# A change to a kernel

A Trainium2 kernel in raw Bass. Each change is traced through the code before it is run; then its result is given, and at the end why.

## The inputs

From the reference program:

~~~python
kernel_name = 'mk_decoder_preln_d2_seqx_r8_9543f6'
~~~

The reference program's inputs, by name, type and shape:

~~~text
x: float32 [8, 128, 256]
ctx_2048: float32 [8, 128, 256]
itok_BxS_0_1023: int32 [8, 128]
L0_attn_w_query: float32 [256, 2048]
L0_attn_wkv_a: float32 [256, 128]
L0_attn_wkv_b: float32 [64, 3072]
L0_attn_kv_norm_w: float32 [64]
L0_attn_out_proj_w: float32 [2048, 256]
L0_xattn_W_kvc: float32 [256, 64]
L0_xattn_W_dq: float32 [256, 96]
L0_xattn_W_uq: float32 [96, 2048]
L0_xattn_W_qr: float32 [96, 1024]
L0_xattn_W_uk: float32 [64, 2048]
L0_xattn_W_kr: float32 [64, 64]
L0_xattn_W_uv: float32 [64, 2048]
L0_xattn_W_o: float32 [2048, 256]
L0_ffn_gate_w: float32 [32, 256]
L0_ffn_gate_b: float32 [32]
L0_ffn_w_gate: float32 [32, 256, 128]
L0_ffn_b_gate: float32 [32, 128]
L0_ffn_w_up: float32 [32, 256, 128]
L0_ffn_b_up: float32 [32, 128]
L0_ffn_w_down: float32 [32, 128, 256]
L0_ffn_b_down: float32 [32, 256]
L1_attn_norm_w: float32 [256]
L1_attn_in_proj_w: float32 [1024, 256]
L1_attn_conv_w: float32 [512, 1, 4]
L1_attn_conv_b: float32 [512]
L1_attn_x_proj_w: float32 [33, 512]
L1_attn_dt_w: float32 [512, 1]
L1_attn_dt_b: float32 [512]
L1_attn_A_log: float32 [512, 16]
L1_attn_D_param: float32 [512]
L1_attn_out_proj_w: float32 [256, 512]
L1_xattn_w: float32 [256]
L1_xattn_u: float32 [256]
L1_ffn_w1: float32 [1024, 256]
L1_ffn_w2: float32 [256, 1024]
~~~

## The kernel

This version passes the check below. Parts that the changes do not touch are left out, as marked.

~~~python
import concourse.bass as bass
from concourse import mybir
from contextlib import ExitStack
fp32 = mybir.dt.float32
bf16 = mybir.dt.bfloat16
i32 = mybir.dt.int32
u32 = mybir.dt.uint32
ALU = mybir.AluOpType
ACT = mybir.ActivationFunctionType
AX = mybir.AxisListType
P = 128
NB = 8
D = 256
DC = D // P
T = NB * P
H = 16
R = 64
# ... lines 18 to 20 left out
VH = 128
E = 32
TOPK = 4
I = 128
NBLK = 64
# ... lines 26 to 35 left out
class Chain:
    def __init__(self, eng, sem):
        self.eng, self.sem, self.base, self.n = eng, sem, 0, 0
    def mark(self, ins):
        ins.then_inc(self.sem, 1)
        self.n += 1
    def wait(self):
        self.eng.wait_ge(self.sem, self.base + self.n)
    def link(self, ins):
        self.mark(ins)
        self.wait()
    def enter(self, i, per):
        self.before, self.per = self.n, per
        self.base, self.n = self.n + i * per, 0
    def leave(self, rounds):
        assert self.n == self.per, (self.n, self.per)
        self.base, self.n = 0, self.before + rounds * self.per
def decoder(nc, a, out):
    ctx = ExitStack()
    with ctx:
        def sem(name):
            return nc.alloc_semaphore(name=name)
        WORDS = 53200
        arena = ctx.enter_context(nc.sbuf_tensor("arena", [P, WORDS], fp32))
        ps = ctx.enter_context(nc.psum_tensor("ps", [P, 8, 512], fp32))
# ... lines 61 to 63 left out
        def view(at, n, pat=None, dt=fp32, parts=P, **dims):
            assert at + n <= WORDS, (at, n)
            v = arena[0:parts, at:at + n]
            if dt is not fp32:
                v = v.bitcast(dt)
            return v.rearrange(pat, **dims) if pat else v
# ... lines 70 to 73 left out
        at = 6144
        ident = view(at, P); at += P
# ... lines 76 to 95 left out
        W0 = 9216
# ... lines 97 to 144 left out
        class Norm:
# ... lines 146 to 176 left out
            def pool(self, eng):
                for k, (first, end) in enumerate(self.parts):
                    some = slice(first, end)
                    eng.wait_ge(self.var_ready, end)
                    eng.tensor_scalar(var_eps[:, some], mv[:, some, 1], LN_EPS, None, ALU.add).then_inc(self.rstd_ready, 1)
                    eng.wait_ge(self.rstd_ready, 2 * k + 1)
                    eng.tensor_tensor(rstd[:, some], var_eps[:, some], neg_half.to_broadcast([P, end - first]),
                                      ALU.pow).then_inc(self.rstd_ready, 1)
# ... lines 185 to 190 left out
            def pe(self, eng, tiles=(0, NB)):
                for b in range(*tiles):
                    eng.wait_ge(self.h_ready, b + 1)
                    if b % 2 == 0 and b >= 4:
                        eng.wait_ge(self.hT_ready, b // 2 - 1)
                    for c in range(DC):
                        at = (b % 2) * D + c * P
                        t = eng.transpose(ps[:, self.banks[(b // 2) % 2], at:at + P], h[:, b, c * P:(c + 1) * P], ident)
                    if b % 2:
                        t.then_inc(self.hT_done, 1)
# ... lines 201 to 286 left out
        def loaded(eng, *names):
            for n in names:
                eng.wait_ge(loads[n][0], loads[n][1])
# ... lines 290 to 299 left out
        with nc.Block() as block:
# ... lines 301 to 353 left out
            def _(eng):
# ... lines 355 to 371 left out
                for b in range(NB):
                    eng.tensor_scalar(maskX[:, b, :], maskX[:, b, :], small[:, 16 + b:17 + b], None,
                                      ALU.subtract).then_inc(s_seg, 1)
                flat = maskX.rearrange("p b t -> p (b t)")
# ... lines 376 to 378 left out
                eng.tensor_scalar(late, flat, 0.0, NEG, ALU.is_gt, ALU.mult).then_inc(s_seg, 1)
                eng.wait_ge(s_seg, 2 + NB)
                eng.tensor_scalar(flat, flat, -8.0, NEG, ALU.is_lt, ALU.mult).then_inc(s_seg, 1)
                eng.wait_ge(s_seg, 3 + NB)
                eng.tensor_tensor(flat, flat, late, ALU.add).then_inc(s_seg, 1)
                for n in range(H):
                    L, p = (LX, n) if n < 8 else (LA, n - 8)
                    eng.wait_ge(vo_done, n + 1)
                    eng.tensor_copy(L["wvo"][R:P, p, :], ps[R:P, 2 + n % 2, D:2 * D]).then_inc(vo_odd, 1)
            @block.scalar
            def _(eng):
# ... lines 390 to 409 left out
                for n in range(H):
                    L, p = (LX, n) if n < 8 else (LA, n - 8)
                    eng.wait_ge(vo_done, n + 1)
                    eng.activation(L["wvo"][0:R, p, :], ps[0:R, 2 + n % 2, 0:D], ACT.Copy).then_inc(vo_even, 1)
# ... lines 414 to 485 left out
        def attention(tag, L, scale, mask, per_batch_mask, prefetch, norm, tail_pe, tail_act):
# ... lines 487 to 574 left out
            def dve_softmax(eng, b, g):
# ... lines 576 to 581 left out
                eng.tensor_tensor(sm[:, d], ps[:, psS + d, :].rearrange("p (h t) -> p h t", h=GH),
                                  m.unsqueeze(1).to_broadcast([P, GH, P]), ALU.add).then_inc(masked, 1)
# ... lines 584 to 586 left out
                eng.tensor_scalar(negm[:, d], mx[:, d], -scale, None, ALU.mult).then_inc(negm_ready, 1)
# ... lines 588 to 591 left out
            def dve_normalise(eng, b, g):
# ... lines 593 to 597 left out
                eng.tensor_tensor(un[:, d], ps[:, psU, 0:GH * R].rearrange("p (h r) -> p h r", h=GH),
                                  rinv[:, d].unsqueeze(2).to_broadcast([P, GH, R]), ALU.mult).then_inc(un_ready, 1)
            def dve_residual(eng, b):
                eng.wait_ge(o_done, 4 * b + 4)
                eng.tensor_tensor(x[:, bass.ds(b, 1), :].rearrange("p a f -> p (a f)"),
                                  x[:, bass.ds(b, 1), :].rearrange("p a f -> p (a f)"),
                                  ps[:, psO, 0:D], ALU.add).then_inc(res_ready, 1)
            def act_exp(eng, b, g):
# ... lines 606 to 610 left out
                for j in range(GH):
                    t = eng.activation(pr[:, d, j, :], sm[:, d, j, :], ACT.Exp, bias=negm[:, d, j:j + 1],
                                       scale=scale, accum_out=rsum[:, d, j:j + 1])
                t.then_inc(exp_done, 1)
            def act_probs(eng, b, g):
# ... lines 616 to 619 left out
                eng.activation(prT[:, d, :], ps[:, psT, :], ACT.Copy).then_inc(prT_ready, 1)
            def act_values(eng, b, g):
# ... lines 622 to 625 left out
                eng.activation(uT[:, d], ps[:, psV, 0:D].rearrange("p (a s) -> p a s", a=2),
                               ACT.Copy).then_inc(uT_ready, 1)
# ... lines 628 to 660 left out
                def _(eng):
                    EX = lambda b, g: act_exp(eng, b, g)
                    PT = lambda b, g: act_probs(eng, b, g)
                    UT = lambda b, g: act_values(eng, b, g)
                    pipeline(eng, NB, [(-2, UT), (0, PT), (1, EX)], [(0, EX)], [(2, UT), (3, UT)])
                    eng.wait_ge(q_done, 4 * NB)
                    for k in range(2):
                        norm.act(eng, pairs=(2 * k, 2 * k + 2))
                        tail_act(eng, k)
                @block.gpsimd
                def _(eng):
                    RO = lambda b, g: pool_rotate(eng, b, g)
                    pipeline(eng, NB, [(3, RO)], [(0, RO), (1, RO), (2, RO)], [])
                    norm.pool(eng)
                @block.sync
                def _(eng):
                    prefetch(eng)
        wgu = view(W0, 16384, "p (c e m) -> p c e m", c=DC, e=E)
# ... lines 679 to 693 left out
        def act_latents(eng, k):
            eng.wait_ge(qc_done, k + 1)
            eng.activation(LX["qc"][0:QC, k * 512:(k + 1) * 512], ps[0:QC, 2 + k, :], ACT.Copy).then_inc(qc_ready, 1)
# ... lines 697 to 702 left out
        def prefetch_down(eng):
# ... lines 704 to 706 left out
            for b in range(NB):
                eng.wait_ge(normM.h_ready, b + 1)
# ... lines 709 to 741 left out
        owner_i = view(o, NBLK, dt=i32); o += NBLK
# ... lines 743 to 760 left out
        with nc.Block() as block:
# ... lines 762 to 782 left out
            def _(eng):
# ... lines 784 to 795 left out
                eng.tensor_tensor(gw, top[:, :, 0:TOPK], top[:, :, 0:1].to_broadcast([P, NB, TOPK]),
                                  ALU.subtract).then_inc(neg_top, 1)
# ... lines 798 to 826 left out
                ch.mark(eng.tensor_tensor(at_blk, blk.unsqueeze(2).to_broadcast([P, NB * TOPK, NBLK]),
                                          iotaJ.unsqueeze(1).to_broadcast([P, NB * TOPK, NBLK]), ALU.is_equal))
# ... lines 829 to 833 left out
                for k in range(4):
                    ns = slice(8 * k, 8 * k + 8)
                    eng.tensor_tensor(at_pos[:, ns], slot[:, ns].unsqueeze(2).to_broadcast([P, 8, P]),
                                      iotaP.unsqueeze(1).to_broadcast([P, 8, P]), ALU.is_equal).then_inc(map_in, 1)
# ... lines 838 to 843 left out
                eng.tensor_tensor(gw, gw, gsum.unsqueeze(2).to_broadcast([P, NB, TOPK]), ALU.mult).then_inc(gw_ready, 1)
                eng.wait_ge(map_done, 2)
                eng.tensor_copy(owner_i[0:1, :], ps[0:1, 7, 0:NBLK]).then_inc(map_ready, 1)
                ch.link(eng.tensor_copy(tok_lo, ps[:, 6, 0:NBLK]))
                eng.scalar_tensor_tensor(tok_i[:, 0:NBLK], ps[:, 6, NBLK:2 * NBLK], float(P), tok_lo, ALU.mult,
# ... lines 849 to 851 left out
            def _(eng):
                eng.wait_ge(neg_top, 1)
                eng.activation(gw, gw, ACT.Exp).then_inc(w_exp, 1)
            @block.tensor
            def _(eng):
# ... lines 857 to 860 left out
                for n in range(NB * TOPK):
                    if n % 8 == 0:
                        eng.wait_ge(map_in, 1 + NB + n // 8 + 1)
                    t = eng.matmul(ps[:, 6, 0:2 * NBLK], at_pos[:, n], id_blk[:, :, n],
# ... lines 865 to 867 left out
                eng.matmul(ps[0:1, 7, 0:NBLK], owner, ident[:, 0:NBLK], start=True, stop=True).then_inc(map_done, 1)
# ... lines 869 to 871 left out
        wcur = view(o, 1024, "p (d c m) -> p d c m", d=2, c=DC); o += 1024
        gate = view(o, 256, "p (d m) -> p d m", d=2); o += 256
        sig = view(o, 256, "p (d m) -> p d m", d=2); o += 256
        up = view(o, 256, "p (d m) -> p d m", d=2); o += 256
        act_ = view(o, 256, "p (d m) -> p d m", d=2); o += 256
        yout = view(o, 1024, "p (u f) -> p u f", u=4); o += 1024
        spread = view(o, 256, "p (b e) -> p b e", b=NB); o += 256
# ... lines 879 to 885 stand in the diff
        wT_done, wT_ready = sem("gate_weightsT_done"), sem("gate_weightsT")
        def early(b, n, s):
            return isinstance(b, int) and s < n
        with nc.Block() as block:
            @block.gpsimd
            def _(eng):
                for s in range(NBLK):
                    u = s % 4
                    if s >= 4:
                        eng.wait_ge(xT_done, s - 3)
                    eng.indirect_dma_start(xin[:, u], None, hd,
                                           bass.IndirectOffsetOnAxis(ap=tok_i[:, s:s + 1].bitcast(u32), axis=0)
                                           ).then_inc(x_in[u], 16)
            @block.sync
            def _(eng):
                for s in range(NBLK):
                    u = s % 4
                    eng.wait_ge(y_ready, s + 1)
                    eng.dma_start(ys[s * P:(s + 1) * P, :], yout[:, u]).then_inc(y_out[u], 16)
                for u in range(4):
                    eng.wait_ge(y_out[u], 16 * (NBLK // 4))
            @block.tensor
            def _(eng):
                def turn(s):
                    d, u = s % 2, s % 4
                    eng.wait_ge(x_in[u], 16 * (s // 4) + 16)
                    if s >= 2:
                        eng.wait_ge(xT_ready, s - 1)
                    for c in range(DC):
                        t = eng.transpose(ps[:, d, c * P:(c + 1) * P], xin[:, u, c * P:(c + 1) * P], ident)
                    t.then_inc(xT_done, 1)
# ... lines 917 to 923 stand in the diff
                        for c in range(DC):
                            t = eng.matmul(ps[:, 2 + d, k * I:(k + 1) * I], wcur[:, d, c, k * I:(k + 1) * I],
                                           xinT[:, d, c, :], start=c == 0, stop=c == DC - 1)
                    t.then_inc(gu_done, 1)
                e_next, e_down = eng.alloc_register("e_next"), eng.alloc_register("e_down")
                def down(s):
                    d = s % 2
                    e = eng.snap(e_down, min_val=0, max_val=E - 1)
                    eng.wait_ge(act_ready, s + 1)
                    if s >= 2:
                        eng.wait_ge(y_ready, s - 1)
                    eng.matmul(ps[:, 6 + d, 0:D], act_[:, d], wdn[:, bass.ds(e, 1), :].rearrange("p a m -> p (a m)"),
                               start=True, stop=True).then_inc(dn_done, 1)
                loaded(eng, "wgu", "wdn")
                eng.reg_load(e_next, owner_i[0:1, 0:1])
                eng.wait_ge(spread_step, 2)
                for g in range(2):
                    t = eng.transpose(ps[:, 4, g * P:(g + 1) * P],
                                      spread[:, 4 * g:4 * g + 4].rearrange("p b e -> p (b e)"), ident)
                t.then_inc(wT_done, 1)
                turn(0)
                turn(1)
                gate_up(0)
# ... lines 947 to 959 stand in the diff
                    d = s % 2
                    eng.wait_ge(xT_done, s + 1)
                    if s >= 2:
                        eng.wait_ge(gu_done, s - 1)
                    eng.activation(xinT[:, d], ps[:, d, 0:D].rearrange("p (c t) -> p c t", c=DC),
                                   ACT.Copy).then_inc(xT_ready, 1)
                def sigmoid(s):
# ... lines 967 to 970 left out
                    eng.activation(sig[:, d], gate[:, d], ACT.Sigmoid, scale=1.702).then_inc(sig_ready, 1)
                def rows(s):
                    u = s % 4
                    eng.wait_ge(dn_done, s + 1)
# ... lines 975 to 987 stand in the diff
                    if s + 1 < NBLK:
                        sigmoid(s + 1)
            @block.vector
            def _(eng):
                e_w = [eng.alloc_register(f"e_w{k}") for k in range(3)]
                def owner_of(s):
                    return eng.snap(e_w[s % 3], min_val=0, max_val=E - 1)
                def weights(s):
# ... lines 996 to 1008 stand in the diff
                                      ALU.min).then_inc(up_ready, 1)
                def gated(s):
                    d = s % 2
                    eng.wait_ge(sig_ready, s + 1)
                    eng.tensor_tensor(gate[:, d], gate[:, d], sig[:, d], ALU.mult).then_inc(gs_ready, 1)
                    eng.wait_ge(gs_ready, s + 1)
                    if s >= 2:
                        eng.wait_ge(dn_done, s - 1)
                    eng.scalar_tensor_tensor(act_[:, d], up[:, d], -6.0, gate[:, d], ALU.max,
                                             ALU.mult).then_inc(act_ready, 1)
                loaded(eng, "wgu", "bias")
                eng.tensor_scalar(bias_gu[:, :, 1], bias_gu[:, :, 1], 1.0, None, ALU.add).then_inc(bias_step, 1)
                weights(0)
                eng.tensor_tensor(prod, pick, gw.rearrange("p b k -> p (b k)").unsqueeze(2).to_broadcast([P, NB * TOPK, E]),
                                  ALU.mult).then_inc(spread_step, 1)
                eng.wait_ge(spread_step, 1)
                eng.tensor_reduce(spread, prod.rearrange("p (b k) e -> p b e k", b=NB), AX.X, ALU.add).then_inc(spread_step, 1)
# ... lines 1026 to 1037 stand in the diff
        magnitude = view(W0 + 8192, 4096, "p (k m) -> p k m", k=2)
        s_comb, bias_done = sem("combine_step"), sem("down_bias_done")
        w1 = view(A0, 2048, "p (k m) -> p k m", k=DC)
        w2 = view(A0 + 2048, 2048, "p (k m) -> p k m", k=IC)
# ... lines 1042 to 1046 left out
        HALVES = ((0, NB // 2), (NB // 2, NB))
        normS = Norm("nS", HALVES, banks=(5, 7))
# ... lines 1049 to 1055 left out
        def scales_in(eng, ch, k):
            some = slice(*HALVES[k])
            eng.wait_ge(normS.var_ready, HALVES[k][1])
# ... lines 1059 to 1062 left out
        def scales_root(eng, k):
            some = slice(*HALVES[k])
            eng.wait_ge(roots_in, k + 1)
            eng.activation(roots[:, :, some], roots[:, :, some], ACT.Sqrt).then_inc(roots_ready, 1)
        def scales_out(eng, ch, k):
            some = slice(*HALVES[k])
# ... lines 1069 to 1071 left out
            for b in range(*HALVES[k]):
                eng.tensor_scalar(h[:, b, :], x[:, b, :], mv[:, b, 0:1], both[:, b:b + 1], ALU.subtract,
                                  ALU.mult).then_inc(normS.h_ready, 1)
# ... lines 1075 to 1080 left out
        with nc.Block() as block:
            @block.sync
            def _(eng):
                load(eng, "vecs", vecs[:, 0:98], a["M_vec"])
                load(eng, "w_in", w_in, a["M_in"])
                eng.wait_ge(gathered[3], 16 * TOPK)
                load(eng, "w1", w1, a["F_w1"])
                eng.wait_ge(gathered[4], 16 * TOPK)
                load(eng, "w2", w2, a["F_w2"])
            @block.scalar
            def _(eng):
                scales_root(eng, 0)
                loaded(eng, "vecs")
                normS.act(eng, nw, pairs=(0, 2))
                for k, w in enumerate((w1, w2)):
                    loaded(eng, f"w{k + 1}")
                    eng.activation(magnitude[:, k], w.rearrange("p k m -> p (k m)"), ACT.Abs,
                                   accum_out=wab[:, k:k + 1]).then_inc(wab_ready, 1)
# ... lines 1099 to 1114 left out
            def _(eng):
                for n in range(NB * TOPK):
                    eng.indirect_dma_start(yg[:, n, :], None, ys,
                                           bass.IndirectOffsetOnAxis(ap=slot_i[:, n:n + 1].bitcast(u32), axis=0)
                                           ).then_inc(gathered[n // TOPK], 16)
# ... lines 1120 to 1178 left out
        t8 = "p (b t) -> p b t"
# ... lines 1180 to 1183 left out
        with nc.Block() as block:
            @block.sync
            def _(eng):
                load(eng, "w_bc", w_bc[:, :, :], a["M_bc"])
                load(eng, "w_bc", w_dt, a["M_dt"])
                load(eng, "w_out", w_out, a["M_out"])
                eng.wait_ge(bcf_ready, 1)
                eng.dma_start(c_rows, bcf[2 * E + ST:3 * E]).then_inc(c_stored, 16)
            @block.gpsimd
            def _(eng):
                for k in range(CT):
                    eng.memset(padded[k][:, :, 0:PAD], 0.0).then_inc(pad_ready, 1)
                for k in range(1, KCONV):
                    eng.wait_ge(tap_ready, k + 1)
                    if k > 1:
                        eng.wait_ge(conv_pool, k - 1)
                    eng.tensor_tensor(taps[0], taps[0], taps[k], ALU.add).then_inc(conv_pool, 1)
                eng.wait_ge(dt_done, 1)
                for c in range(CT):
                    eng.tensor_scalar(diagD[:, c], ident, Dp[:, c:c + 1], None, ALU.mult).then_inc(diag_ready, 1)
            @block.tensor
            def _(eng):
# ... lines 1206 to 1237 left out
                for c in range(CT):
# ... lines 1239 to 1245 left out
                    for b in range(NB):
                        at = (b % 4) * P
# ... lines 1248 to 1250 left out
            def _(eng):
                scales_root(eng, 1)
                normS.act(eng, nw, pairs=(2, 4))
                for c in range(CT):
                    eng.wait_ge(in_done, c + 1)
                    r = 2 * c
                    eng.activation(padded[c][:, :, PAD:], ps[:, r:r + 2, :].rearrange("p k (b t) -> p (k b) t", b=4),
                                   ACT.Copy).then_inc(xi_ready, 1)
# ... lines 1259 to 1265 left out
                for k in range(KCONV):
                    w = 4 * (CT - 1) + k
                    eng.activation(taps[k].rearrange(t8, b=NB), padded[CT - 1][:, :, k:k + P], ACT.Copy,
                                   scale=cw[:, w:w + 1]).then_inc(tap_ready, 1)
# ... lines 1270 to 1279 left out
                eng.activation(negA, negA, ACT.Exp).then_inc(s_negA, 1)
                for c in range(CT):
# ... lines 1282 to 1284 left out
                    eng.activation(ez[c], ez[c], ACT.Exp, scale=-1.0).then_inc(s_actm, 1)
                for c in range(CT):
                    eng.wait_ge(s_actm, 2 * CT)
                    eng.activation(ez[c], ez[c], ACT.Ln, bias=1.0).then_inc(sp_ready, 1)
                for c in (2, 3):
                    gate_in(c)
                for c in range(CT):
                    eng.wait_ge(dtuT_done, c + 1)
                    r = DTUT_BANK[c]
                    eng.activation(dtuT[:, :, c, :], ps[:, r:r + 2, :].rearrange("p k (b m) -> p (k b) m", b=4),
                                   ACT.Copy).then_inc(dtuT_ready, 1)
# ... lines 1296 to 1355 left out
        dBuT_done, dA_ready, h_ready = sem("scan_dBuT"), sem("scan_dA"), sem("scan_h")
# ... lines 1357 to 1374 left out
        with nc.Block() as block:
            @block.sync
            def _(eng):
                eng.wait_ge(c_stored, 16)
                for i in range(2 * ST):
                    if i >= 4:
                        eng.wait_ge(hC_ready, 2 * (i - 4) + 2)
                    n = i % ST
                    eng.dma_start(Csb[i % 4], c_rows[n:n + 1, :].to_broadcast([P, T])).then_inc(c_in[i % 4], 16)
            @block.tensor
            def _(eng):
                def dBu_in(s):
                    if s >= 2:
                        eng.wait_ge(h_ready, s - 1)
# ... lines 1389 to 1397 left out
                    for b in range(NB):
                        at = (b % 4) * P
# ... lines 1400 to 1421 left out
                for s in range(SLOTS + 2):
                    if s + 1 < SLOTS:
                        dBu_in(s + 1)
                    if s == SLOTS:
                        loaded(eng, "w_out")
                        eng.wait_ge(y_gated, 2)
                        eng.wait_ge(h_ready, SLOTS)
# ... lines 1429 to 1433 left out
            def _(eng):
                def decay(s):
# ... lines 1436 to 1438 left out
                    else:
                        eng.wait_ge(h_ready, s - 3)
                    eng.activation(dA[s % 4].rearrange(t8, b=NB)[:, :, 1:P], dts[:, c].rearrange(t8, b=NB)[:, :, 1:P],
                                   ACT.Exp, scale=negA[:, ST * c + n:ST * c + n + 1]).then_inc(dA_ready, 1)
                def scaled(i, first, end):
# ... lines 1444 to 1448 left out
                    for b in range(first, end):
                        eng.activation(sT[:, j % 2, b, :], dtuT[:, b, 2 * cp:2 * cp + 2, :].rearrange("p c m -> p (c m)"),
                                       ACT.Copy, scale=B_tok[:, b, n:n + 1]).then_inc(sT_ready, 1)
# ... lines 1452 to 1457 left out
            def _(eng):
# ... lines 1459 to 1462 left out
                def scan(s):
# ... lines 1464 to 1470 left out
                    eng.tensor_tensor_scan(hst[s % 4], dA[s % 4], psD[s % 2].rearrange("p k m -> p (k m)"), 0.0,
                                           ALU.mult, ALU.add).then_inc(h_ready, 1)
# ... lines 1473 to 1484 left out
                eng.wait_ge(h_ready, SLOTS)
# ... lines 1486 to 1492 left out
            def _(eng):
                for u in range(4):
                    eng.memset(dA[u].rearrange(t8, b=NB)[:, :, 0:1], 0.0).then_inc(dA_zero, 1)
                for s in range(SLOTS - 1):
                    i = state(s)
                    eng.wait_ge(h_ready, s + 1)
                    eng.wait_ge(c_in[i % 4], 16 * (i // 4 + 1))
# ... lines 1500 to 1518 stand in the diff
                load(eng, "uw", wkv_u, a["W_u"])
                load(eng, "uw", wkv_w, a["W_w"])
                load(eng, "vT", vT, a["ctxT"])
            @block.tensor
            def _(eng):
                for b in range(NB):
# ... lines 1525 to 1533 stand in the diff
                        eng.tensor_tensor(x[:, b], x[:, b], ps[:, 4 + b % 4, 0:D], ALU.add).then_inc(op_ready, 1)
                    if b:
                        eng.wait_ge(op_ready, b)
                        normW.dve_stats(eng, b - 1)
                    if b == NB // 2:
# ... lines 1539 to 1653 stand in the diff
                    if b == NB // 2:
# ... lines 1655 to 1669 stand in the diff
        g1 = view(o, 2048, "p (d f) -> p d f", d=2); o += 2048
        g2 = view(o, 2048, "p (d f) -> p d f", d=2); o += 2048
        gq = view(o, 1024, "p (d f) -> p d f", dt=bf16, d=2); o += 1024
        gqT = view(o, 1024, "p (d k t) -> p d k t", dt=bf16, d=2, k=IC); o += 1024
# ... lines 1674 to 1691 left out
        def quantise(eng, ch, dst, src, tmp, r, sc):
            ch.link(eng.tensor_scalar(tmp, src, r, sc, ALU.mult, ALU.mult))
            ch.link(eng.tensor_scalar(tmp, tmp, MAGIC, MAGIC + 127.0, ALU.add, ALU.min))
            return eng.tensor_scalar(dst, tmp, -MAGIC, -128.0, ALU.add, ALU.max)
        with nc.Block() as block:
            @block.sync
            def _(eng):
                for b in range(NB):
                    eng.wait_ge(x_ready, b + 1)
                    eng.dma_start(out[:, b], x[:, b]).then_inc(stored, 16)
                eng.wait_ge(stored, 16 * NB)
            @block.gpsimd
            def _(eng):
                normF.pool_mean_square(eng, r1_ready, ss1)
                eng.tensor_scalar(ss1, ss1, 1e-24 / D, None, ALU.max).then_inc(r1_ready, 1)
                eng.wait_ge(r1_ready, 3)
                eng.tensor_tensor(r1, ss1, neg_half.to_broadcast([P, NB]), ALU.pow).then_inc(r1_ready, 1)
                for b in range(NB):
                    eng.wait_ge(ss2_ready, b + 1)
                    eng.tensor_scalar(ss2[:, b:b + 1], ss2[:, b:b + 1], 1e-24, 1.0 / INNER, ALU.max, ALU.mult).then_inc(r2_ready, 1)
                    eng.wait_ge(r2_ready, 2 * b + 1)
                    eng.tensor_tensor(r2[:, b:b + 1], ss2[:, b:b + 1], neg_half, ALU.pow).then_inc(r2_ready, 1)
            @block.vector
            def _(eng):
                ch = Chain(eng, s_f)
                eng.wait_ge(normF.h_ready, NB)
# ... lines 1718 to 1746 left out
            def _(eng):
                def turned(k):
                    (first, end), bank = TURNS[k]
                    eng.wait_ge(hqT_done, k + 1)
                    eng.activation(hqT[:, first:end], bank.rearrange("p (b k t) -> p b k t", k=DC, t=P),
                                   ACT.Copy).then_inc(hqT_ready, 1)
                def inner_turned(b):
# ... lines 1754 to 1756 left out
                    eng.activation(gqT[:, b % 2], psb[:, 6, :].rearrange("p (k t) -> p k t", k=IC),
                                   ACT.Copy).then_inc(gqT_ready, 1)
                turned(0)
                for b in range(NB):
                    d = b % 2
                    eng.wait_ge(up_done, b + 1)
                    eng.activation(g1[:, d], ps[:, 2 + 2 * d:4 + 2 * d, :].rearrange("p k m -> p (k m)"), ACT.Gelu,
                                   scale=f1[:, b:b + 1]).then_inc(g1_ready, 1)
# ... lines 1765 to 1776 left out
            def _(eng):
                def turn(k):
# ... lines 1779 to 1782 left out
                    for b in range(first, end):
                        for c in range(DC):
                            at = (b - first) * D + c * P
# ... lines 1786 to 1821 left out
def kernel(**inputs):
# ... lines 1823 to 1830 left out
    def chunked(w, parts=P):
# ... lines 1832 to 1853 left out
    vT = wkvb[:, :, R:].transpose(2, 1, 0)
# ... lines 1855 to 1857 left out
    kc, kp = kva[..., :R], kva[..., R:]
# ... lines 1859 to 1866 left out
    vT = g["L0_xattn_W_uv"].reshape(R, H, VH).transpose(2, 1, 0)
# ... lines 1868 to 1900 left out
~~~

## The check

Each version is built for the chip and then run in the instruction-level simulator with its race detector on. The run must end, and the outputs must be finite and agree with the reference within bounds. A version can fail by a data race, a semaphore race, a deadlock, NaN or inf, wrong values, a read of memory that it has not written, or a refusal by the build. The simulator fills memory that was never written with NaN and refuses most reads of bytes that still belong to an earlier tile.

## Change 1, to the kernel above

~~~diff
--- before.py
+++ after.py
@@ -879,7 +879,8 @@
         assert o <= 51104
         x_in = [sem(f"block_in{u}") for u in range(4)]
         y_out = [sem(f"block_out{u}") for u in range(4)]
-        xT_done, xT_ready, w_ready, gu_done = sem("xT_done"), sem("xT_ready"), sem("block_weights"), sem("gu_done")
+        xT_done, xT_ready, gu_done = sem("xT_done"), sem("xT_ready"), sem("gu_done")
+        wg_ready, wu_ready = sem("block_gate_weights"), sem("block_up_weights")
         gate_ready, up_ready, sig_ready = sem("gate_ready"), sem("up_ready"), sem("sig_ready")
         gs_ready, act_ready, dn_done, y_ready = sem("gs_ready"), sem("act_ready"), sem("dn_done"), sem("y_ready")
         bias_step, spread_step = sem("bias_step"), sem("spread_step")
@@ -917,7 +918,8 @@
                 def gate_up(s):
                     d = s % 2
                     eng.wait_ge(xT_ready, s + 1)
-                    eng.wait_ge(w_ready, s + 1)
+                    eng.wait_ge(wg_ready, s + 1)
+                    eng.wait_ge(wu_ready, s + 1)
                     if s >= 2:
                         eng.wait_ge(up_ready, s - 1)
                     for k in range(2):
@@ -947,13 +949,14 @@
                 for s in range(NBLK + 1):
                     if s + 2 < NBLK:
                         turn(s + 2)
+                    if s + 1 < NBLK:
+                        gate_up(s + 1)
                     if s >= 1:
                         down(s - 1)
                     if s < NBLK:
                         eng.reg_mov(e_down, e_next)
                     if s + 1 < NBLK:
                         eng.reg_load(e_next, owner_i[0:1, s + 1:s + 2])
-                        gate_up(s + 1)
             @block.scalar
             def _(eng):
                 def tokens(s):
@@ -975,13 +978,26 @@
                     if s >= 4:
                         eng.wait_ge(y_out[u], 16 * (s // 4))
                     eng.activation(yout[:, u], ps[:, 6 + s % 2, 0:D], ACT.Copy).then_inc(y_ready, 1)
+                e_a = eng.alloc_register("e_a")
+                def up_weights(s):
+                    eng.reg_load(e_a, owner_i[0:1, s:s + 1])
+                    if s >= 2:
+                        eng.wait_ge(gu_done, s - 1)
+                    e = eng.snap(e_a, min_val=0, max_val=E - 1)
+                    eng.activation(wcur[:, s % 2, :, I:2 * I],
+                                   wgu[:, :, bass.ds(e, 1), I:2 * I].rearrange("p c a m -> p c (a m)"),
+                                   ACT.Copy).then_inc(wu_ready, 1)
+                loaded(eng, "wgu")
+                up_weights(0)
                 eng.wait_ge(wT_done, 1)
                 eng.activation(weightT, ps[:, 4, 0:2 * P].rearrange("p (g t) -> p g t", g=2), ACT.Copy).then_inc(wT_ready, 1)
                 tokens(0)
+                up_weights(1)
                 tokens(1)
                 sigmoid(0)
                 for s in range(NBLK + 1):
                     if s + 2 < NBLK:
+                        up_weights(s + 2)
                         tokens(s + 2)
                     if s >= 1:
                         rows(s - 1)
@@ -996,13 +1012,14 @@
                     eng.reg_load(e_w[s % 3], owner_i[0:1, s:s + 1])
                     if s >= 2:
                         eng.wait_ge(gu_done, s - 1)
-                    eng.tensor_copy(wcur[:, s % 2], wgu[:, :, bass.ds(owner_of(s), 1), :].rearrange("p c a m -> p c (a m)")
-                                    ).then_inc(w_ready, 1)
+                    eng.tensor_copy(wcur[:, s % 2, :, 0:I],
+                                    wgu[:, :, bass.ds(owner_of(s), 1), 0:I].rearrange("p c a m -> p c (a m)")
+                                    ).then_inc(wg_ready, 1)
                 def limits(s):
                     d, e = s % 2, owner_of(s)
                     eng.wait_ge(gu_done, s + 1)
                     if s >= 2:
-                        eng.wait_ge(sig_ready, s - 1)
+                        eng.wait_ge(act_ready, s - 1)
                     eng.tensor_scalar(gate[:, d], ps[:, 2 + d, 0:I], bias_gu[:, bass.ds(e, 1), 0], 7.0, ALU.add,
                                       ALU.min).then_inc(gate_ready, 1)
                     eng.tensor_scalar(up[:, d], ps[:, 2 + d, I:2 * I], bias_gu[:, bass.ds(e, 1), 1], 8.0, ALU.add,
@@ -1026,12 +1043,12 @@
                 weights(1)
                 eng.wait_ge(bias_step, 1)
                 limits(0)
-                gated(0)
-                for s in range(NBLK - 1):
+                for s in range(NBLK):
                     if s + 2 < NBLK:
                         weights(s + 2)
-                    limits(s + 1)
-                    gated(s + 1)
+                    if s + 1 < NBLK:
+                        limits(s + 1)
+                    gated(s)
         first_layer.close()
         yg = view(W0, 8192, "p (n f) -> p n f", f=D)
         gathered = [sem(f"gathered{b}") for b in range(NB)]
@@ -1500,19 +1517,34 @@
                     if s >= 4:
                         eng.wait_ge(y_done, s - 3)
                     eng.tensor_tensor(hC[s % 4], hst[s % 4], Csb[i % 4], ALU.mult).then_inc(hC_ready, 1)
-        TP = P + 1
         o = W0
         vT = view(o, 2048, "p (c t) -> p c t", c=DC); o += 2048
         wkv_u = view(o, 2); o += 2
         wkv_w = view(o, 2); o += 2
-        names = ("kp", "wp", "op", "no", "a1", "e1", "a2", "e2", "ev", "pp", "qp", "num", "den", "tmp")
-        W = {n: [view(o + NB * TP * (2 * k + c), NB * TP, "p (b t) -> p b t", b=NB) for c in range(DC)]
-             for k, n in enumerate(names)}
-        o += NB * TP * 2 * len(names)
-        assert o <= 51104
-        flat = lambda v: v.rearrange("p b t -> p (b t)")
+        names = ("wp", "op", "sv", "sn", "zv", "zn", "ev", "tmp", "qp", "pp", "den", "num")
+        W = {}
+        for k, n in enumerate(names):
+            W[n] = []
+            for c in range(DC):
+                if o + T + 8 > W0 + 16384 and o < W0 + 20480:
+                    o = W0 + 20480
+                W[n].append(view(o, T + 8)); o += T + 8
+        assert o <= 51104, o
         op_done, op_ready = sem("out_proj_done"), sem("out_proj_added")
         normW = Norm("nW", parts=HALVES)
+        normF = Norm("nF", parts=HALVES)
+        kT_done, edges, o_ready = sem("wkv_kT"), sem("wkv_edges"), sem("wkv_max")
+        s_ready, z_ready2 = sem("wkv_s"), sem("wkv_z")
+        relu_step = sem("wkv_relu")
+        a2_ready, e2_ready, a1_ready, e1_ready = sem("wkv_a2"), sem("wkv_e2"), sem("wkv_a1"), sem("wkv_e1")
+        ev_ready, tmp_ready, s_w = sem("wkv_ev"), sem("wkv_e1v"), sem("wkv_step")
+        den_ready, num_ready, ln_ready, inv_ready = sem("den_ready"), sem("num_ready"), sem("ln_ready"), sem("inv_ready")
+        yw_ready, yT_done, xw_ready = sem("wkv_y"), sem("wkv_T_done"), sem("wkv_added")
+        BIG = 1.0e38
+        tb = "p (b t) -> p b t"
+        def two_banks(r):
+            return ps[:, r:r + 2, :].rearrange("p k m -> p (k m)")
+        K_BANK, A2_BANK, A1_BANK = (0, 2), (4, 0), (6, 2)
         with nc.Block() as block:
             @block.sync
             def _(eng):
@@ -1525,9 +1557,72 @@
                     if b >= 4:
                         eng.wait_ge(op_ready, b - 3)
                     out_project(eng, b, range(2 if b < 4 else 0, CT)).then_inc(op_done, 1)
-                normW.pe(eng)
+                for b in range(NB):
+                    eng.wait_ge(normW.h_ready, b + 1)
+                    for c in range(DC):
+                        at = (b % 4) * P
+                        t = eng.transpose(ps[:, K_BANK[c] + b // 4, at:at + P], h[:, b, c * P:(c + 1) * P], ident)
+                    t.then_inc(kT_done, 1)
+                for b in range(NB):
+                    if b == 0:
+                        eng.wait_ge(yw_ready, DC)
+                    if b >= 4:
+                        eng.wait_ge(xw_ready, b - 3)
+                    for c in range(DC):
+                        t = eng.transpose(ps[:, 4 + b % 4, c * P:(c + 1) * P], W["num"][c][:, b * P:(b + 1) * P], ident)
+                    t.then_inc(yT_done, 1)
+            @block.gpsimd
+            def _(eng):
+                loaded(eng, "uw")
+                for c in range(DC):
+                    eng.tensor_copy(W["wp"][c][:, 0:T], wkv_w[:, c:c + 1].to_broadcast([P, T])).then_inc(edges, 1)
+                for c in range(DC):
+                    for n, v in (("sv", -BIG), ("zv", BIG)):
+                        eng.memset(W[n][c][:, 0:T].rearrange(tb, b=NB)[:, :, 0:1], v).then_inc(edges, 1)
+                    for n in ("qp", "pp"):
+                        eng.memset(W[n][c][:, 0:1], 0.0).then_inc(edges, 1)
+                eng.wait_ge(edges, DC)
+                for c in range(DC):
+                    eng.memset(W["wp"][c][:, 0:T].rearrange(tb, b=NB)[:, :, 0:1], -BIG).then_inc(edges, 1)
+                normW.pool(eng)
+                loaded(eng, "vT")
+                for c in range(DC):
+                    eng.wait_ge(e2_ready, c + 1)
+                    eng.tensor_tensor(W["ev"][c][:, 0:T], W["sv"][c][:, 0:T], vT[:, c], ALU.mult).then_inc(ev_ready, 1)
+                    eng.wait_ge(e1_ready, c + 1)
+                    eng.tensor_tensor(W["tmp"][c][:, 0:T], W["zn"][c][:, 0:T], vT[:, c], ALU.mult).then_inc(tmp_ready, 1)
+                normF.pool(eng)
+            @block.scalar
+            def _(eng):
+                for c in range(DC):
+                    w = {n: W[n][c][:, 0:T] for n in names}
+                    r = 4 * c
+                    eng.wait_ge(s_ready, c + 1)
+                    eng.wait_ge(edges, 5 * DC)
+                    eng.activation(w["sn"], w["sv"], ACT.Relu, scale=-1.0).then_inc(relu_step, 1)
+                    eng.wait_ge(relu_step, r + 1)
+                    eng.activation(w["sv"], w["sv"], ACT.Relu).then_inc(relu_step, 1)
+                    eng.activation(two_banks(A2_BANK[c]), w["sn"], ACT.Exp, scale=-1.0).then_inc(a2_ready, 1)
+                    eng.wait_ge(relu_step, r + 2)
+                    eng.activation(w["sv"], w["sv"], ACT.Exp, scale=-1.0).then_inc(e2_ready, 1)
+                    eng.wait_ge(z_ready2, c + 1)
+                    eng.activation(w["zn"], w["zv"], ACT.Relu, scale=-1.0).then_inc(relu_step, 1)
+                    eng.wait_ge(relu_step, r + 3)
+                    eng.activation(w["zv"], w["zv"], ACT.Relu).then_inc(relu_step, 1)
+                    eng.activation(w["zn"], w["zn"], ACT.Exp, scale=-1.0).then_inc(e1_ready, 1)
+                    eng.wait_ge(relu_step, r + 4)
+                    if c:
+                        eng.wait_ge(z_ready2, DC)
+                    eng.activation(two_banks(A1_BANK[c]), w["zv"], ACT.Exp, scale=-1.0).then_inc(a1_ready, 1)
+                for c in range(DC):
+                    w = {n: W[n][c][:, 0:T] for n in names}
+                    eng.wait_ge(den_ready, c + 1)
+                    eng.activation(w["sn"], w["den"], ACT.Ln).then_inc(ln_ready, 1)
+                    eng.wait_ge(ln_ready, c + 1)
+                    eng.activation(w["sn"], w["sn"], ACT.Exp, scale=-1.0).then_inc(inv_ready, 1)
             @block.vector
             def _(eng):
+                ch = Chain(eng, s_w)
                 for b in range(NB + 1):
                     if b < NB:
                         eng.wait_ge(op_done, b + 1)
@@ -1539,115 +1634,47 @@
                         normW.dve_variance(eng, 0)
                 normW.dve_variance(eng, 1)
                 normW.dve(eng, True)
-            @block.gpsimd
-            def _(eng):
-                normW.pool(eng)
-            @block.scalar
-            def _(eng):
-                normW.act(eng, into=W["kp"])
-        normF = Norm("nF", parts=HALVES)
-        num_ready, den_ready, inv_ready = sem("num_ready"), sem("den_ready"), sem("inv_ready")
-        s_w, edges, yw_ready = sem("wkv_step"), sem("wkv_edges"), sem("wkv_y")
-        op_scanned, no_ready = sem("wkv_max"), sem("wkv_no")
-        pre = {n: sem("wkv_pre_" + n) for n in ("a2", "e2", "e1", "a1")}
-        ex = {n: sem("wkv_exp_" + n) for n in ("a2", "e2", "e1", "a1")}
-        ev_ready, tmp_ready = sem("wkv_ev"), sem("wkv_e1v")
-        yT_done, xw_ready = sem("wkv_T_done"), sem("wkv_added")
-        BIG = -1.0e38
-        with nc.Block() as block:
-            @block.gpsimd
-            def _(eng):
+                eng.wait_ge(kT_done, NB)
+                eng.wait_ge(edges, 6 * DC)
                 for c in range(DC):
-                    eng.memset(W["kp"][c][:, :, 0:1], BIG).then_inc(edges, 1)
+                    w = {n: W[n][c][:, 0:T] for n in names}
+                    b3 = {n: w[n].rearrange(tb, b=NB) for n in ("sv", "zv", "op")}
+                    k = two_banks(K_BANK[c])
+                    k3 = k.rearrange(tb, b=NB)
+                    u_, w_ = wkv_u[:, c:c + 1], wkv_w[:, c:c + 1]
+                    eng.tensor_tensor_scan(w["op"], w["wp"], k, -BIG, ALU.add, ALU.max).then_inc(o_ready, 1)
+                    eng.wait_ge(o_ready, c + 1)
+                    eng.scalar_tensor_tensor(b3["sv"][:, :, 1:], b3["op"][:, :, 0:P - 1], w_, k3[:, :, 1:], ALU.add,
+                                             ALU.subtract).then_inc(s_ready, 1)
+                    eng.scalar_tensor_tensor(b3["zv"][:, :, 1:], k3[:, :, 1:], u_, b3["op"][:, :, 0:P - 1], ALU.add,
+                                             ALU.subtract).then_inc(z_ready2, 1)
                 for c in range(DC):
-                    for n in ("a2", "e2", "ev"):
-                        eng.memset(W[n][c][:, :, 0:1], 0.0).then_inc(edges, 1)
-                def exponents(c):
-                    w = {n: W[n][c] for n in names}
-                    eng.wait_ge(op_scanned, c + 1)
-                    eng.tensor_tensor(w["e2"][:, :, 1:], w["kp"][:, :, 1:], w["op"][:, :, 1:],
-                                      ALU.subtract).then_inc(pre["e2"], 1)
-                    eng.wait_ge(no_ready, c + 1)
-                    eng.tensor_tensor(w["a1"][:, :, 1:], w["op"][:, :, 0:P], w["no"][:, :, 1:],
-                                      ALU.subtract).then_inc(pre["a1"], 1)
-                def values(c):
-                    v = vT[:, c].rearrange(t8, b=NB)
-                    eng.wait_ge(ex["e2"], c + 1)
-                    eng.tensor_tensor(W["ev"][c][:, :, 1:], W["e2"][c][:, :, 1:], v, ALU.mult).then_inc(ev_ready, 1)
-                    eng.wait_ge(ex["e1"], c + 1)
-                    eng.tensor_tensor(W["tmp"][c][:, :, 1:], W["e1"][c][:, :, 1:], v, ALU.mult).then_inc(tmp_ready, 1)
-                exponents(0)
-                loaded(eng, "vT")
-                values(0)
-                exponents(1)
-                values(1)
-                normF.pool(eng)
-            @block.scalar
-            def _(eng):
+                    w = {n: W[n][c][:, 0:T] for n in names}
+                    a2, a1 = two_banks(A2_BANK[c]), two_banks(A1_BANK[c])
+                    eng.wait_ge(a2_ready, c + 1)
+                    eng.wait_ge(e2_ready, c + 1)
+                    ch.mark(eng.tensor_tensor_scan(W["qp"][c][:, 1:T + 1], a2, w["sv"], 0.0, ALU.mult, ALU.add))
+                    eng.wait_ge(ev_ready, c + 1)
+                    ch.link(eng.tensor_tensor_scan(W["pp"][c][:, 1:T + 1], a2, w["ev"], 0.0, ALU.mult, ALU.add))
+                    eng.wait_ge(a1_ready, c + 1)
+                    eng.wait_ge(e1_ready, c + 1)
+                    ch.link(eng.tensor_tensor(a2, a1, w["qp"], ALU.mult))
+                    eng.tensor_tensor(w["den"], a2, w["zn"], ALU.add).then_inc(den_ready, 1)
+                    ch.link(eng.tensor_tensor(a1, a1, w["pp"], ALU.mult))
+                    eng.wait_ge(tmp_ready, c + 1)
+                    eng.tensor_tensor(w["num"], a1, w["tmp"], ALU.add).then_inc(num_ready, 1)
                 for c in range(DC):
-                    for n in ("a2", "e2", "e1", "a1"):
-                        eng.wait_ge(pre[n], c + 1)
-                        if n in ("a2", "e2"):
-                            eng.wait_ge(edges, 4 * DC)
-                        eng.activation(W[n][c][:, :, 1:], W[n][c][:, :, 1:], ACT.Exp).then_inc(ex[n], 1)
-                for c in range(DC):
-                    eng.wait_ge(den_ready, c + 1)
-                    eng.wait_ge(ev_ready, c + 1)
-                    eng.activation(W["e2"][c][:, :, 1:], W["den"][c][:, :, 0:P], ACT.Ln).then_inc(inv_ready, 1)
-                for c in range(DC):
-                    r0 = W["e2"][c][:, :, 1:]
-                    eng.wait_ge(inv_ready, DC)
-                    eng.activation(r0, r0, ACT.Exp, scale=-1.0).then_inc(inv_ready, 1)
-            @block.vector
-            def _(eng):
-                ch = Chain(eng, s_w)
-                loaded(eng, "uw")
-                eng.wait_ge(edges, DC)
-                for c in range(DC):
-                    w = {n: W[n][c] for n in names}
-                    u_, w_ = wkv_u[:, c:c + 1], wkv_w[:, c:c + 1]
-                    k, o_prev, o_now = w["kp"][:, :, 1:], w["op"][:, :, 0:P], w["op"][:, :, 1:]
-                    ch.link(eng.tensor_scalar(w["wp"][:, :, 1:], k, 0.0, w_, ALU.mult, ALU.add))
-                    ch.link(eng.memset(w["wp"][:, :, 0:1], BIG))
-                    eng.tensor_tensor_scan(flat(w["op"]), flat(w["wp"]), flat(w["kp"]), BIG, ALU.add,
-                                           ALU.max).then_inc(op_scanned, 1)
-                    eng.wait_ge(op_scanned, c + 1)
-                    eng.scalar_tensor_tensor(w["a2"][:, :, 1:], o_prev, w_, o_now, ALU.add,
-                                             ALU.subtract).then_inc(pre["a2"], 1)
-                    eng.scalar_tensor_tensor(w["no"][:, :, 1:], k, u_, o_prev, ALU.add, ALU.max).then_inc(no_ready, 1)
-                    eng.wait_ge(no_ready, c + 1)
-                    eng.scalar_tensor_tensor(w["e1"][:, :, 1:], k, u_, w["no"][:, :, 1:], ALU.add,
-                                             ALU.subtract).then_inc(pre["e1"], 1)
-                for c in range(DC):
-                    w = {n: W[n][c] for n in names}
-                    num, den = w["num"][:, :, 0:P], w["den"][:, :, 0:P]
-                    eng.wait_ge(ex["a2"], c + 1)
-                    eng.wait_ge(ex["e2"], c + 1)
-                    ch.link(eng.tensor_tensor_scan(flat(w["qp"]), flat(w["a2"]), flat(w["e2"]), 0.0, ALU.mult, ALU.add))
-                    eng.wait_ge(ex["a1"], c + 1)
-                    eng.wait_ge(ex["e1"], c + 1)
-                    ch.link(eng.tensor_tensor(den, w["a1"][:, :, 1:], w["qp"][:, :, 0:P], ALU.mult))
-                    eng.tensor_tensor(den, den, w["e1"][:, :, 1:], ALU.add).then_inc(den_ready, 1)
-                    eng.wait_ge(ev_ready, c + 1)
-                    ch.link(eng.tensor_tensor_scan(flat(w["pp"]), flat(w["a2"]), flat(w["ev"]), 0.0, ALU.mult, ALU.add))
-                    ch.link(eng.tensor_tensor(num, w["a1"][:, :, 1:], w["pp"][:, :, 0:P], ALU.mult))
-                    eng.wait_ge(tmp_ready, c + 1)
-                    eng.tensor_tensor(num, num, w["tmp"][:, :, 1:], ALU.add).then_inc(num_ready, 1)
-                for c in range(DC):
-                    w = {n: W[n][c] for n in names}
-                    num, den = w["num"][:, :, 0:P], w["den"][:, :, 0:P]
-                    r0, t0 = w["e2"][:, :, 1:], w["e1"][:, :, 1:]
-                    eng.wait_ge(inv_ready, DC + c + 1)
+                    w = {n: W[n][c][:, 0:T] for n in names}
+                    r0, t0 = w["sn"], w["zv"]
+                    eng.wait_ge(inv_ready, c + 1)
+                    ch.link(eng.tensor_tensor(t0, w["den"], r0, ALU.mult))
+                    ch.link(eng.scalar_tensor_tensor(t0, t0, -2.0, r0, ALU.add, ALU.mult))
                     eng.wait_ge(num_ready, c + 1)
-                    eng.wait_ge(den_ready, c + 1)
-                    eng.wait_ge(tmp_ready, c + 1)
-                    ch.link(eng.tensor_tensor(t0, den, r0, ALU.mult))
-                    ch.link(eng.scalar_tensor_tensor(t0, t0, -2.0, r0, ALU.add, ALU.mult))
-                    eng.scalar_tensor_tensor(num, t0, -1.0, num, ALU.mult, ALU.mult).then_inc(yw_ready, 1)
+                    eng.scalar_tensor_tensor(w["num"], t0, -1.0, w["num"], ALU.mult, ALU.mult).then_inc(yw_ready, 1)
                 for b in range(NB + 1):
                     if b < NB:
                         eng.wait_ge(yT_done, b + 1)
-                        eng.tensor_tensor(x[:, b], x[:, b], ps[:, 2 + b % 4, 0:D], ALU.add).then_inc(xw_ready, 1)
+                        eng.tensor_tensor(x[:, b], x[:, b], ps[:, 4 + b % 4, 0:D], ALU.add).then_inc(xw_ready, 1)
                     if b:
                         eng.wait_ge(xw_ready, b)
                         normF.dve_stats(eng, b - 1)
@@ -1655,15 +1682,6 @@
                         normF.dve_variance(eng, 0)
                 normF.dve_variance(eng, 1)
                 normF.dve(eng, True)
-            @block.tensor
-            def _(eng):
-                eng.wait_ge(yw_ready, DC)
-                for b in range(NB):
-                    if b >= 4:
-                        eng.wait_ge(xw_ready, b - 3)
-                    for c in range(DC):
-                        t = eng.transpose(ps[:, 2 + b % 4, c * P:(c + 1) * P], W["num"][c][:, b, 0:P], ident)
-                    t.then_inc(yT_done, 1)
         o = W0
         hq = view(o, 1024, "p (b f) -> p b f", dt=bf16, b=NB); o += 1024
         hqT = view(o, 1024, "p (b k t) -> p b k t", dt=bf16, b=NB, k=DC); o += 1024
~~~

### Trace

1. Hunks in order.
- Semaphores: `w_ready` becomes `wg_ready` and `wu_ready`.
- `gate_up` waits on both.
- PE issues `gate_up(s + 1)` before `down(s - 1)`.
- ACT gains `up_weights`, with register `e_a`, writing `wcur[..., I:2I]`.
- DVE `weights` copies only columns `0:I`; `limits` waits `act_ready`; `limits(s+1)` precedes `gated(s)`.
- WKV: new layout of twelve names without the padding column, a skip of W0+16384..W0+20480, two blocks merged into one, k, a2 and a1 in PSUM, and Relu/Exp in place of subtract/Exp.
- `normF` now runs in the block of `normW`.

2. Weight halves. For s=0 and 1 neither writer waits, since both slots are fresh. For s=2 both wait `gu_done` 1, so `gate_up(0)` has read slot 0. `gate_up(2)` waits `wg_ready` 3 and `wu_ready` 3, each incremented by one engine only. ACT reads `owner_i`, written in an earlier block, and `wgu` after `loaded`. The slice `0:I` of one expert groups a size-1 axis with a 128-element run; this is a legal stride pattern, and only the grouping routine could object.

3. Can the new PE order deadlock? At trip s, `gate_up(s+1)` needs `xT_ready` s+2, `wg_ready` s+2, `wu_ready` s+2 and `up_ready` s. With s=5: `tokens(6)` and `up_weights(6)` are in ACT trip 4, ahead of `rows(3)`. ACT trip 3 ends after `rows(2)`, which needs `down(2)` in PE trip 3, and `sigmoid(4)`, which needs `limits(4)` in DVE trip 3, itself fed by `gate_up(4)` in PE trip 3. `weights(6)` in DVE trip 4 follows `gated(3)`, needing `sigmoid(3)` and `down(1)`. All lie earlier. `down(4)` in PE trip 5 needs `gated(4)`, DVE trip 4, after `limits(5)`, which needs `gate_up(5)` from PE trip 4. At s=64 only `down(63)` remains; DVE trip 63 runs `gated(63)`. No cycle.

4. Slots of `gate`, `up` and `sig`. `limits(2)` writes slot 0; `act_ready` 1 means `gated(0)` ended, and that had waited `sig_ready` 1, so both readers of `gate` and the reader of `up` are finished. `sigmoid(2)` follows `gate_ready` 3, which follows the same completion, so `sig` slot 0 is free whatever the omitted wait says. `gated(s)` waits `gs_ready`, from an instruction issued after the `up` write; the Trainium skill states that the VectorE queue is strict FIFO. `act_` slot 0 is guarded by `dn_done` 1. Register `e_w[(s+2)%3]` differs from the one used by `limits(s+1)`. PSUM banks 2 and 3 are guarded by `up_ready`, incremented by the second reader of the bank.

5. WKV layout. W0=9216; `vT` ends at 11264, the two vectors at 11268. Each view is 1032 words. Thirteen fit, up to 24684; the next would end at 25716 > 25600, so o jumps to 29696. Eleven more end at 41048, under 51104. Is anything live under `wp`, `sv`, `zv`, `qp`, `pp` when Pool fills them during `out_project`? The places of the gated y and `w_out` are in omitted lines. The 4096-word skip matches CT*T if CT is 4, but `w_out` stays unseen, so no fault can be shown here.

6. Edges. Pool increments `edges` 2 for `wp`, 8 for sv, zv, qp and pp, then 2 for `wp` column 0 after waiting 2: total 12. ACT waits 10, DVE 12, matching `5 * DC` and `6 * DC`. The two `wp` copies are first in Pool's order, so value 2 is met by them; the skill describes GpSimdE's queue as FIFO, each core serving its own partitions, and completion is waited before the overwrite.

7. Does the arithmetic agree? s = o_prev + w - k; a2 = exp(-relu(-s)), e2 = exp(-relu(s)); these equal exp(o_prev+w-o) and exp(k-o) for o = max(o_prev+w, k). z = k+u-o_prev gives e1 = exp(-relu(-z)), a1 = exp(-relu(z)). At t=0, s=-1e38 gives a2=0 and e2=1; z=1e38 gives e1=1 and a1=0. The scan starts at -1e38 plus -1e38 = -2e38, finite in fp32, and the max picks k. At column 128 `wp` is -1e38 again, so the batch resets. `qp[:, 1:T+1]` is written, and `qp[:, 0:T]` holds the state before each token; column 0 is zero by memset, and carryover at batch starts is multiplied by zero. Values stay finite.

8. Operand rules. The first scan has SBUF `wp` and PSUM k; each `scalar_tensor_tensor` has one PSUM input; `tensor_tensor(a2, a1, qp)` reads only a1 from PSUM and writes fp32. Pool touches `sv`, `zn`, `vT`, `ev`, `tmp`, all SBUF. The skill allows VectorE one PSUM tensor input and fp32 writes, and forbids PSUM to GpSimd; both hold.

9. Banks. Out projection uses 4..7; DVE has passed `op_ready` 8 before k is read. kT puts c=0 in banks 0,1 and c=1 in 2,3, b=7 at bank 1 or 3, columns 384..511. ACT writes a2(0) in 4,5 after `s_ready` 1 and a1(0) in 6,7. a2(1) goes to 0,1: ACT had waited `z_ready2` 1, the last reader of k(0). a1(1) goes to 2,3 after `z_ready2` 2, the last reader of k(1). DVE touches a2(0) and a1(0) only after `a2_ready` and `a1_ready`. PE's later transposes into 4..7 wait `yw_ready` 2, behind the completed num and den; b=4 waits `xw_ready` 1.

10. SBUF in-place steps. ACT waits `relu_step` 1 before overwriting `sv`, 2 before its exp, 3 before overwriting `zv`, 4 before the last exp; c=1 uses 5..8. Ln into `sn` follows `den_ready`, which DVE reached after `a2_ready`. `zv` as `t0` follows `a1_ready`. The chain link after the pp scan covers the qp mark too, so a2 may be overwritten. `ln_ready` and `inv_ready` each have one producer. `num` waits `num_ready`.

11. Does `normF` collide with `normW` on `mv`, `rstd` or `h`? DVE waited `kT_done` 8, hence all `normW` h writes and their reads ended. Pool's `rstd` work preceded them, and `normF.pool` waits its own `var_ready`. Pool's ev(0), tmp(0), ev(1), tmp(1) order matches ACT's e2, e1 order, so nothing circles.

12. Weighing: no printed line gives a failure. The riskiest new access is ACT's a2(1) write over k(0) in banks 0,1, closed by the ACT wait on `z_ready2` 1. The residual risk is the unseen placement of `w_out` under early Pool writes, plus the size-1 grouping. A pass is forecast.

Verdict before the run: it passes the check (chance of passing: 76 in 100).

### Result

The version passed the check. It also gave the right result on a Trainium2 chip.

## Why change 1 passed

A near version failed with a data race:

~~~text
RaceCondition: Single-core race (core 0)
WRITE(arena) without proper synchronization with prior op READ(arena) which is DVE instruction #731, but this WRITE is only synchronized with DVE instructions through #730.
Prior Instruction I-6732 : DVE TensorScalarPtr wait:S[gs_ready]>=1 out=[dt.float32@arena_set+49152:[[53200, 128], [1, 128]]] in=[dt.float32@arena_set+48896:[[53200, 128], [1, 128]], -6, dt.float32@arena_set+48384:[[53200, 128], [1, 128]]] op0=AluOpType.max reverse0=False op1=AluOpType.mult reverse1=False apply_transpose=False is_tensor_scalar_addr=False is_scalar_tensor_tensor=True is_tensor_tensor_scan=False negate_second_output=False  update:S[act_ready]++1
[cut]
~~~

From that version to this one:

~~~diff
--- before.py
+++ after.py
@@ -1020,5 +1020,5 @@
                     eng.wait_ge(gu_done, s + 1)
                     if s >= 2:
-                        eng.wait_ge(sig_ready, s - 1)
+                        eng.wait_ge(act_ready, s - 1)
                     eng.tensor_scalar(gate[:, d], ps[:, 2 + d, 0:I], bias_gu[:, bass.ds(e, 1), 0], 7.0, ALU.add,
                                       ALU.min).then_inc(gate_ready, 1)
~~~

The place most easily broken is the reuse of `gate` and `up` slot 0 after `limits(s + 1)` moved ahead of `gated(s)`. DVE now issues `limits(1)`, `gated(0)`, `limits(2)`. `limits(2)` writes `gate[:, 0]` and `up[:, 0]`, which the `scalar_tensor_tensor` of `gated(0)` reads. `eng.wait_ge(act_ready, s - 1)` is `act_ready` >= 1 there, the increment of that very reader.

The near version waited `sig_ready` >= 1, which only shows `sigmoid(0)` done. Its message names the reader as #731 with `gs_ready` >= 1, reading offsets 48896 (`up`) and 48384 (`gate`) and writing 49152 (`act_`). It says the write is synchronized only through #730, likely the multiply of `gated(0)`. The write is cut from the message; likely it is the first `tensor_scalar` of `limits(2)`, into `gate[:, 0]`.

Before the change, `gated(1)` stood between `gated(0)` and `limits(2)`. Its wait on `gs_ready` >= 2 covered an instruction later than that reader.

The deciding rule comes from the message: the checker wants a wait that covers the completion of the reader, by its own increment or a later DVE compute instruction's, or an explicit drain, even within DVE. Whether the near version would harm a chip was not run.

In the WKV part, the wait on `z_ready2` 1 keeps a2(1) off k(0), and 2 keeps a1(1) off k(1).

The trace in hindsight. The forecast was right. Step 4 decided it: "`act_ready` 1 means `gated(0)` ended", exactly the order that the near version lacked. Step 12 instead ranked the a2(1) write as riskiest; that one is closed too.

Step 8 is false at "each `scalar_tensor_tensor` has one PSUM input": the two that read `k3` have one, while the two on `t0` and `num` have none, which is also legal.

Step 5 rested on left-out lines for what `w_out` and the gated y occupy, step 4 on a left-out wait for `sigmoid`, and step 2 left the size-1 grouping open. The pass settles the grouping for the build, and shows no fault from the early Pool writes.

To carry over. When a double-buffered producer is moved ahead of a consumer on the same DVE queue, check that the wait before the slot's rewrite counts the completion of its last reader, since the wait of an instruction formerly in between may have covered it.
